# A change to a kernel

A Trainium2 kernel in raw Bass. Each change is traced through the code before it is run; then its result is given, and at the end why.

## The inputs

The reference program's inputs, by name, type and shape:

~~~text
x: float32 [32, 64, 1024]
itok_B_0_15: int32 [32]
itok_B_0_2: int32 [32]
itok_B_3_7: int32 [32]
L0_cond_weights: float32 [16, 64, 64]
L1_cond_weights: float32 [16, 64, 64]
L2_cond_W: float32 [1024, 1024]
L2_cond_lora_A: float32 [5, 1024, 32]
L2_cond_lora_B_w: float32 [1024, 32]
L3_cond_weight: float32 [8, 1024, 1024]
~~~

## The kernel

This version passes the check below. Parts that the changes do not touch are left out, as marked.

~~~python
import contextlib
import numpy as np
import concourse.bass as bass
from concourse import mybir
F32 = mybir.dt.float32
F32R = mybir.dt.float32r
I32 = mybir.dt.int32
ALU = mybir.AluOpType
ACT = mybir.ActivationFunctionType
AX = mybir.AxisListType
P = 128
B, T, D = 32, 64, 1024
NC_, NL, R, NA = 16, 5, 32, 8
KT = D // P
PAIRS = B // 2
CH = 4
CT = B * T // CH
CB = B // CH
CP = PAIRS // CH
SLOTS = B // 2 + NA // 2
SURE = B // 2
RAW = 4
RING = 12
UNIT = 2 * D
HALF = KT // 2
WARM = 26
BATCH0, BATCH1, SINGLE = (0, 5), (5, 5), (10, 1)
LOAD_A, LOAD_B = (11, 1), (12, 1)
THIS = (13, 4)
PLACE_A, PLACE_B, NEXT_A = (17, 2), (19, 2), (21, 2)
NEXT_B = PLACE_A
MORE = (23, 1)
WORD = 24
N_SLOTS, N_ACTIVE, ADAPTER = 0, 1, 2
HEAD = 16
C_E, C_S, C_B = 0, NA, NA + SLOTS
C_SIZE = C_B + B
def constants():
    small = np.zeros((1, C_SIZE), np.float32)
    small[0, C_E:C_E + NA] = np.arange(NA)
    small[0, C_S:C_S + SLOTS] = np.arange(SLOTS)
    small[0, C_B:C_B + B] = np.arange(B)
    before = np.tril(np.ones((B, B), np.float32), -1).reshape(1, B * B)
    eye = np.concatenate([np.eye(P), np.concatenate([np.eye(T)] * 2)], axis=1).astype(np.float32)
    return small, before, eye
def build(nc, xt, indices, w0t, w1, wt, lora_a, lora_b, w3t, small_c, before_c, eye_c, out):
    at = [1152]
    def sb(name, shape, dtype, offset=None):
        size = 4 * int(np.prod(shape[1:]))
        if offset is None:
            offset = at[0]
            at[0] += (size + 31) // 32 * 32
        return nc.alloc_sbuf_tensor_at(name, shape, dtype, offset=offset)
# ... lines 54 to 58 left out
    stage = sb("stage", [P, 2, D], F32)
    st = sb("st", [P, 2, 2, P], F32R)
# ... lines 61 to 77 left out
    before = xT[0:1, 1, 2 * CT:4 * CT]
# ... lines 79 to 81 left out
    def unit(g, part):
        return ring[:, g * UNIT + part * D:g * UNIT + (part + 1) * D]
    ps = [nc.alloc_psum_tensor(f"ps{i}", [P, 2, 512], F32) for i in range(4)]
    ps_low = ps[2]
    l2_banks = [ps[i][:, j, :] for i in (0, 1, 3) for j in range(2)]
    NB = len(l2_banks)
    def ps_l2(c, o):
        return l2_banks[(KT * c + o) % NB]
    def acc(i):
        return ps[(1, 3)[i % 2]]
    mixed_ps = [ps[0], ps[2]]
    sem = {}
    def s(name):
        if name not in sem:
            sem[name] = nc.alloc_semaphore(name)
        return sem[name]
    def x3_split(slot, k, start, n):
        at_slot = 2 * P * (slot % 2) + start
        return aT[:, 0, k, at_slot:at_slot + n]
    def r_tile(h):
        return aT[:, 1, 2 * h:2 * h + 2, :].rearrange("p k n -> p (k n)")
    tab = aT[:, 1, HALF:KT, :].rearrange("p k (c n) -> p (k c) n", n=P)
    def in_two(ap):
        return ap.rearrange("p (q n) -> p q n", q=2)
    def adapter_raw(t):
        return in_two(raw[:, t % RAW, :])
    def adapter_loaded(t, n):
        return s(f"raw{t % RAW}"), n * 32 + 16 * (t // RAW + 2)
    def w_unit(u):
        return u // 2, u % 2
    def w_raw(u):
        return half_w(raw[:, u, :] if u < RAW else late(u))
    def wait_w(eng, u):
        eng.wait_ge(s(f"raw{u}") if u < RAW else s(f"w_raw{u}"), 16)
    def wait_x(eng, c, k):
        if c == 0:
            eng.wait_ge(s(f"x0_{k}"), 16)
        else:
            eng.wait_ge(s(f"x_in{c}"), 32)
    def low_parts_of(part):
        return ps_low[:, :, :].rearrange("p a (j t n) -> p (a j) t n", t=2, n=P)[:, :, part, :]
    def of_batch(ap, h):
        return ap.rearrange("p (j h n) -> p j h n", h=2, n=T)[:, :, h, :]
    def a_raw_of(b):
        return a_raw[:, b % CB, :], s(f"a_raw{b % CB}"), 16 * (b // CB + 1)
    def w_diagonals(u):
        q, h = w_unit(u)
        return [k for k in (2 * q, 2 * q + 1) if k // HALF == h]
    def w_dst(u, part):
        q, h = w_unit(u)
        v = ring[:, :].rearrange("p (g t n) -> p g t n", t=2, n=D)
        return v[:, HALF * h:HALF * (h + 1), part, 256 * q:256 * (q + 1)]
    def slot_word(eng, slot):
        return eng.value_load(plan[0:1, HEAD + slot:HEAD + slot + 1], min_val=0, max_val=2 ** WORD - 1)
    def get(word, field):
        return (word >> field[0]) & (2 ** field[1] - 1)
    def batches(word):
        return [get(word, BATCH0), get(word, BATCH1)]
    def ring_place(eng, word, field):
        return nc.s_assert_within(eng.snap(get(word, field) * (HALF * UNIT)), 0, (RING - HALF) * UNIT)
    def head(eng, i, lo, hi):
        return eng.value_load(plan[0:1, i:i + 1], min_val=lo, max_val=hi)
    BEFORE3 = 8 * CH
    with nc.Block() as block:
        @block.sync
        def _(sp):
            xv = xt.rearrange("(k p) n -> p k n", p=P)
            wv = wt.rearrange("(k p) o -> p k o", p=P)
            def load_w(u):
                q, h = w_unit(u)
                sp.dma_start(w_raw(u), wv[:, HALF * h:HALF * (h + 1), 256 * q:256 * (q + 1)])\
                  .then_inc(s(f"raw{u}") if u < RAW else s(f"w_raw{u}"), 16)
            def load_x0(k):
                sp.dma_start(xT[:, k, 0:CT], xv[:, k, 0:CT]).then_inc(s(f"x0_{k}"), 16)
            def load_x(c):
                for h in range(2):
                    ks = slice(HALF * h, HALF * (h + 1))
                    sp.dma_start(xT[:, ks, CT * c:CT * (c + 1)], xv[:, ks, CT * c:CT * (c + 1)]).then_inc(s(f"x_in{c}"), 16)
            def load_a(b):
                if b >= CB:
                    sp.wait_ge(s("a_lo"), b - CB + 1)
                dst, loaded, _ = a_raw_of(b)
                l = sp.value_load(toks[0:1, 1, b:b + 1], min_val=0, max_val=NL - 1)
                sp.dma_start(dst, lora_a[bass.ds(l, 1), :, :].rearrange("a p n -> p (a n)")).then_inc(loaded, 16)
            sp.dma_start(w1_s, w1).then_inc(s("w1"), 16)
            sp.dma_start(w0_s, w0t).then_inc(s("w0"), 16)
# ... lines 168 to 176 left out
            for b in range(CB):
                load_a(b)
            sp.wait_ge(s("w_lo"), 1)
            sp.dma_start(b_raw, lora_b).then_inc(s("b_raw"), 16)
            for u in range(RAW, KT):
# ... lines 182 to 185 left out
            for b in range(CB, 3 * CB):
                load_a(b)
            sp.wait_ge(s("w_lo"), KT)
            sp.wait_ge(s("plan"), 1)
            load_x(2)
# ... lines 191 to 193 left out
            def load_adapter(n, t0):
                e = sp.value_load(plan[0:1, bass.ds(n + ADAPTER, 1)], min_val=0, max_val=NA - 1)
                for t in range(t0, t0 + HALF):
                    sp.wait_ge(s("w_lo"), n * KT + (t + KT - RAW + 1))
                    src = w3t[bass.ds(e, 1), t * P:(t + 1) * P, :].rearrange("a p (q n) -> p (a q) n", q=2)
                    sp.dma_start(adapter_raw(t), src).then_inc(s(f"raw{t % RAW}"), 16)
            def first_adapters(k, t0):
                e = head(sp, ADAPTER + k, 0, NA - 1)
                for t in range(t0, t0 + HALF):
                    sp.wait_ge(s("w_lo"), KT * k + t + KT - RAW + 1)
                    src = w3t[bass.ds(e, 1), t * P:(t + 1) * P, :].rearrange("a p (q n) -> p (a q) n", q=2)
                    sp.dma_start(adapter_raw(t), src).then_inc(s(f"raw{t % RAW}"), 16)
            def store(i, word):
                rows, single = batches(word), get(word, SINGLE)
                sp.wait_ge(s("staged"), 2 * (i + 1))
                with sp.If(single < 1):
                    for h in range(2):
                        sp.dma_start(out[bass.ds(rows[h], 1), :, :].rearrange("a t d -> (a t) d"),
                                     stage[h * T:(h + 1) * T, i % 2, :]).then_inc(s(f"stored{i}"), 16)
                with sp.If(single > 0):
                    for t in range(0, T, T // 2):
                        sp.dma_start(out[bass.ds(rows[0], 1), t:t + T // 2, :].rearrange("a t d -> (a t) d"),
                                     stage[t:t + T // 2, i % 2, :]).then_inc(s(f"stored{i}"), 16)
            n_slots, n_active = head(sp, N_SLOTS, SURE, SLOTS), head(sp, N_ACTIVE, 1, NA)
            sp.wait_ge(s("b_split"), 2)
            first_adapters(0, 0)
            first_adapters(0, HALF)
            with sp.If(n_active > 1):
                first_adapters(1, 0)
            def step(i, earlier):
                word = slot_word(sp, i)
                with sp.If(get(word, LOAD_A) > 0):
                    load_adapter(sp.snap(get(word, THIS)), HALF)
                with sp.If(get(word, MORE) > 0):
                    load_adapter(sp.snap(get(word, THIS) + 1), 0)
                if i:
                    store(i - 1, earlier)
                return word
            word = None
            for i in range(SURE):
                word = step(i, word)
            with contextlib.ExitStack() as nested:
                for i in range(SURE, SLOTS):
                    with sp.If(n_slots == i):
                        store(i - 1, word)
                    nested.enter_context(sp.If(n_slots > i))
                    word = step(i, word)
                store(SLOTS - 1, word)
            for i in range(SLOTS):
                if i < SURE:
                    sp.wait_ge(s(f"stored{i}"), 32)
                else:
                    with sp.If(n_slots > i):
                        sp.wait_ge(s(f"stored{i}"), 32)
        @block.gpsimd
        def _(pool):
            pool.memset(st[:, :, :, :].bitcast(F32), 0.0).then_inc(s("zeroed"), 1)
            pool.wait_ge(s("zeroed"), 1)
            pool.wait_ge(s("eye"), 16)
            as_f32 = lambda ap: ap.bitcast(F32)
            def adapter_eyes(t0, n):
                for t in range(t0, t0 + HALF):
                    pool.wait_ge(*adapter_loaded(t, n))
                    q, col = divmod(P * t, D // 2)
                    dst = adapter_raw(t)[:, q, col:col + P]
                    pool.tensor_tensor(dst, dst, eye[:, 0:P], ALU.add).then_inc(s("a_eye"), 1)
            def slot_lo(i, word, tiles=(0, KT)):
                which = batches(word)
                ks = slice(*tiles)
                before_it = 2 * i + 2 if i else 2 * (tiles[0] // HALF)
                for h in range(2):
                    pool.wait_ge(s("s_hi"), before_it + h + 1)
                    pool.tensor_tensor(x3_split(i, ks, P + h * T, T), xT[:, ks, bass.ds(which[h] * T, T)],
                                       as_f32(x3_split(i, ks, h * T, T)), ALU.subtract).then_inc(s("s_lo"), 1)
            def mixers(i, word):
                if i >= 2:
                    pool.wait_ge(s("mixed"), i - 1)
                elif i == 0:
                    pool.wait_ge(s("tab_lo"), 1)
                for h, b in enumerate(batches(word)):
                    c = pool.value_load(toks[0:1, 0, bass.ds(b, 1)], min_val=0, max_val=NC_ - 1)
                    own = slice(h * T, (h + 1) * T)
                    if i or h:
                        pool.wait_ge(s("st"), 4 * i + 2 * h)
                    pool.tensor_copy(st[:, i % 2, h, 0:T], as_f32(tab[:, bass.ds(c, 1), 0:T])).then_inc(s("st"), 1)
                    pool.wait_ge(s("st"), 4 * i + 2 * h + 1)
                    pool.tensor_copy(st[own, i % 2, h, T:P], as_f32(tab[own, bass.ds(c, 1), T:P])).then_inc(s("st"), 1)
                pool.wait_ge(s("st"), 4 * (i + 1))
            adapter_eyes(0, 0)
            word = slot_word(pool, 0)
# ... lines 284 to 287 left out
            def step(i, earlier, word):
                following = slot_word(pool, i + 1) if i + 1 < SLOTS else None
                if i + 1 < SURE:
                    slot_lo(i + 1, following)
                elif i + 1 < SLOTS:
                    with pool.If(n_slots > i + 1):
                        slot_lo(i + 1, following)
                if i == 0:
                    with pool.If(n_active > 1):
                        adapter_eyes(0, 1)
                mixers(i, word)
                for w in ([], [earlier, word])[i] if i < 2 else [word]:
                    with pool.If(get(w, LOAD_A) > 0):
                        adapter_eyes(HALF, pool.snap(get(w, THIS)))
                    with pool.If(get(w, MORE) > 0):
                        adapter_eyes(0, pool.snap(get(w, THIS) + 1))
                return word, following
# ... lines 305 to 312 left out
        def _(act):
            act.dma_start(eye[:, :], eye_c).then_inc(s("eye"), 16)
            act.dma_start(toks[:, :, :], indices).then_inc(s("toks"), 16)
            def w_hi(u):
                if w_diagonals(u):
                    act.wait_ge(s("w_eye"), sum(len(w_diagonals(v)) for v in range(u + 1)))
                else:
                    wait_w(act, u)
                act.activation(w_dst(u, 0), w_raw(u), ACT.Copy)\
                   .then_inc(s("w_hi"), 1)
            def a_hi(c, k):
                wait_x(act, c, k)
                if c:
                    act.wait_ge(s("steps"), KT * (c - 1) + k + 1)
                act.activation(aT[:, 0, k, :], xT[:, k, CT * c:CT * (c + 1)], ACT.Copy).then_inc(s("x_hi"), 1)
            def lora_hi(b):
                src, loaded, value = a_raw_of(b)
                act.wait_ge(loaded, value)
                act.wait_ge(s("low"), b // CB)
                act.activation(a_sel[:, b % CB // 2, :, b % 2, 0, :],
                               src.rearrange("p (k r) -> p k r", r=R), ACT.Copy).then_inc(s("a_hi"), 1)
            def low_out(c):
                act.wait_ge(s("low"), c + 1)
                act.activation(low[:, :].rearrange("p (j n) -> p j n", n=P), low_parts_of(1), ACT.Copy).then_inc(s("low_cols"), 1)
                act.wait_ge(s("low_sum"), c + 1)
                act.wait_ge(s("steps"), KT * c)
                for h, src, dst, n in ((0, 0, 0, 2), (1, 2, 2, 1), (1, 2, 0, 2), (0, 0, 3, 1), (1, 2, 3, 1)):
                    act.activation(of_batch(low_split[R * dst:R * (dst + n), :], h),
                                   of_batch(low[R * src:R * (src + n), :], h), ACT.Copy).then_inc(s("low_hi"), 1)
            def l2_out(c, o):
                if o < KT - 1:
                    act.wait_ge(s("l2"), (KT - 1) * c + o + 1)
                else:
                    act.wait_ge(s("steps"), KT * (c + 1))
                act.activation(xT[:, o, CT * c:CT * (c + 1)], ps_l2(c, o), ACT.Copy).then_inc(s("x3"), 1)
            w_hi(0)
            for k in range(HALF):
# ... lines 350 to 354 left out
            for h in range(2):
                act.activation(mix_tab[:, 512 * h:512 * (h + 1)], ps_low[:, h, :], ACT.Copy).then_inc(s("mix_tab"), 1)
            w_hi(2)
            w_hi(3)
            for b in range(CB):
                lora_hi(b)
            act.wait_ge(s("b_raw"), 16)
            act.activation(b_split[:, :], b_raw, ACT.Copy, scale=0.5).then_inc(s("b_split"), 1)
            def adapter_hi(t, dst, count8):
                act.wait_ge(s("a_eye"), count8 + (t + 1))
                act.activation(dst, adapter_raw(t), ACT.Copy).then_inc(s("w_hi"), 1)
            for c in range(CH):
                low_out(c)
# ... lines 368 to 385 left out
                if c + 1 < CH:
                    l2_out(c, KT - 1)
            def slot_hi(i, word, tiles=(0, KT)):
                which = batches(word)
                ks = slice(*tiles)
                act.wait_ge(s("steps"), BEFORE3 + (KT * (i - 1) if i else tiles[1] - KT))
                for h in range(2):
                    act.activation(x3_split(i, ks, h * T, T), xT[:, ks, bass.ds(which[h] * T, T)], ACT.Copy).then_inc(s("s_hi"), 1)
            def rows_hi(i):
                act.wait_ge(s("steps"), BEFORE3 + KT * (i + 1))
                if i:
                    act.wait_ge(s("mixed"), i)
                for h in range(2):
                    own = slice(h * T, (h + 1) * T)
                    act.activation(r_tile(h)[own, :], acc(i)[own, :, :].rearrange("p a n -> p (a n)"), ACT.Copy)\
                       .then_inc(s("r_hi"), 1)
            def mixed_cols(i, word):
                single = get(word, SINGLE)
                act.wait_ge(s("mixed"), i + 1)
                if i >= 2:
                    act.wait_ge(s(f"stored{i - 2}"), 32)
                with act.If(single < 1):
                    for h in range(2):
                        own, other = slice(h * T, (h + 1) * T), slice((1 - h) * T, (2 - h) * T)
                        act.activation(stage[own, i % 2, :], mixed_ps[h][other, :, :].rearrange("p a n -> p (a n)"), ACT.Copy)\
                           .then_inc(s("cols"), 1)
                with act.If(single > 0):
                    for n in range(2):
                        act.activation(stage[0:T, i % 2, 512 * n:512 * (n + 1)], mixed_ps[0][T:P, n, :], ACT.Copy)\
                           .then_inc(s("cols"), 1)
            act.wait_ge(s("plan"), 1)
            act.wait_ge(s("x3"), KT * CH - 1)
            word = slot_word(act, 0)
            slot_hi(0, word, (0, HALF))
            l2_out(CH - 1, KT - 1)
            act.wait_ge(s("x3"), KT * CH)
            slot_hi(0, word, (HALF, KT))
            for t in range(HALF, KT):
                adapter_hi(t, in_two(unit(t - HALF, 0)), 0)
                if t == HALF + 1:
                    slot_hi(1, slot_word(act, 1))
            act.activation(tab[:, :, 0:T], mix_tab.rearrange("p (c n) -> p c n", n=T), ACT.Copy).then_inc(s("tab_hi"), 1)
            n_slots = head(act, N_SLOTS, SURE, SLOTS)
            def adapter_part(i, word, flag, place, tiles):
                with act.If(get(word, flag) > 0):
                    count8 = act.snap(get(word, THIS) * KT)
                    off = ring_place(act, word, place)
                    for t in range(*tiles):
                        done = KT * (i - 1) + t + HALF + 1 if t < HALF else KT * i + t - HALF + 1
                        act.wait_ge(s("steps"), BEFORE3 + done)
                        adapter_hi(t, in_two(ring[:, bass.ds(off + t % HALF * UNIT, D)]), count8)
            def step(i, earlier, word):
                following = slot_word(act, i + 1) if i + 1 < SLOTS else None
                if i:
                    rows_hi(i - 1)
                if 0 < i < SURE - 1:
                    slot_hi(i + 1, following)
                elif i and i + 1 < SLOTS:
                    with act.If(n_slots > i + 1):
                        slot_hi(i + 1, following)
                if i == 1:
                    adapter_part(0, earlier, LOAD_A, NEXT_A, (0, HALF))
                    adapter_part(0, earlier, LOAD_B, NEXT_B, (HALF, KT))
                if i:
                    adapter_part(i, word, LOAD_A, NEXT_A, (0, HALF))
                    adapter_part(i, word, LOAD_B, NEXT_B, (HALF, KT))
                    mixed_cols(i - 1, earlier)
                return word, following
            def last(i, word):
                rows_hi(i)
                mixed_cols(i, word)
            earlier = None
            for i in range(SURE):
                earlier, word = step(i, earlier, word)
            with contextlib.ExitStack() as nested:
                for i in range(SURE, SLOTS):
                    with act.If(n_slots == i):
                        last(i - 1, earlier)
                    nested.enter_context(act.If(n_slots > i))
                    earlier, word = step(i, earlier, word)
                last(SLOTS - 1, earlier)
        @block.vector
        def _(dve):
# ... lines 469 to 472 left out
            v = w1_s.rearrange("p (c n) -> p c n", n=T)
            dve.tensor_tensor(v, v, eye[:, P:P + T].unsqueeze(1).to_broadcast([P, half, T]), ALU.add).then_inc(s("w01i"), 1)
            dve.wait_ge(s("w0"), 16)
            dve.tensor_tensor(w0_twice, w0_s.rearrange("p (c n) -> p c n", n=T).unsqueeze(2).to_broadcast([P, half, 2, T]),
                              eye[:, P:P + T].unsqueeze(1).unsqueeze(1).to_broadcast([P, half, 2, T]), ALU.add)\
               .then_inc(s("w01i"), 1)
            def w_eye(u):
                if w_diagonals(u):
                    wait_w(dve, u)
                q, h = w_unit(u)
                for k in w_diagonals(u):
                    dst = w_raw(u)[:, k - HALF * h, (k - 2 * q) * P:(k - 2 * q + 1) * P]
                    dve.tensor_tensor(dst, dst, eye[:, 0:P], ALU.add).then_inc(s("w_eye"), 1)
            def w_lo(u):
                dve.wait_ge(s("w_hi"), u + 1)
                dve.tensor_tensor(w_dst(u, 1), w_raw(u), as_f32(w_dst(u, 0)), ALU.subtract).then_inc(s("w_lo"), 1)
            def w_pair(u):
                w_eye(u)
                w_eye(u + 1)
                w_lo(u)
                w_lo(u + 1)
            def a_lo(c, k):
                dve.wait_ge(s("x_hi"), KT * c + k + 1)
                dve.tensor_tensor(aT[:, 1, k, :], xT[:, k, CT * c:CT * (c + 1)], as_f32(aT[:, 0, k, :]), ALU.subtract)\
                   .then_inc(s("x_lo"), 1)
            def lora_lo(b):
                dve.wait_ge(s("a_hi"), b + 1)
                v = a_sel[:, b % CB // 2, :, b % 2, :, :]
                dve.tensor_tensor(v[:, :, 1, :], a_raw_of(b)[0].rearrange("p (k r) -> p k r", r=R),
                                  as_f32(v[:, :, 0, :]), ALU.subtract).then_inc(s("a_lo"), 1)
            def low_parts(c):
                v = low[:, :].rearrange("p (j n) -> p j n", n=P)
                dve.wait_ge(s("low_cols"), c + 1)
                dve.tensor_tensor(v, low_parts_of(0), v, ALU.add).then_inc(s("low_sum"), 1)
                for h, src in ((0, 0), (1, 2)):
                    dve.wait_ge(s("low_hi"), 5 * c + h + 1)
                    rows = slice(R * src, R * (src + 1))
                    dve.tensor_tensor(of_batch(low_split[2 * R:3 * R, :], h), of_batch(low[rows, :], h),
                                      as_f32(of_batch(low_split[rows, :], h)), ALU.subtract).then_inc(s("low_lo"), 1)
            def make_plan():
                steps = []
                def do(emit, *args):
                    steps.append((emit, args))
                used = [C_SIZE]
                def cells(n):
                    used[0] += n
                    assert used[0] <= D
                    return small[:, used[0] - n:used[0]]
                def rows(ap, n, m):
                    return ap.unsqueeze(1).to_broadcast([1, n, m])
                def cols(ap, n, m):
                    return ap.unsqueeze(2).to_broadcast([1, n, m])
                def grid(i, n, m):
                    return tmp[i][:, 0:n * m].rearrange("o (n m) -> o n m", m=m)
                def tt(dst, a, b, op):
                    do(dve.tensor_tensor, dst, a, b, op)
                def ts(dst, a, k1, op1, k2=None, op2=None):
                    do(dve.tensor_scalar, dst, a, k1, k2, *((op1,) if op2 is None else (op1, op2)))
                def total(dst, src):
                    do(dve.reduce_sum, dst, src, AX.X)
                def weighted(dst, g, weights, n, m, spare=1):
                    tt(grid(spare, n, m), g, weights, ALU.mult)
                    total(dst, grid(spare, n, m))
# ... lines 536 to 562 left out
                S = SLOTS
# ... lines 564 to 592 left out
                def put(field, src, factor=1.0):
                    do(dve.scalar_tensor_tensor, word, src, factor * 2.0 ** field[0], word, ALU.mult, ALU.add)
# ... lines 595 to 621 left out
                return steps
            def take(steps, done, n):
                for emit, args in steps[done:done + n]:
                    dve.wait_ge(s("chain"), done)
                    done += 1
                    emit(*args).then_inc(s("plan" if done == len(steps) else "chain"), 1)
                return done
            w_eye(0)
# ... lines 630 to 640 left out
            dve.scalar_tensor_tensor(b_split[3 * R:, :], b_raw[3 * R:, :], 0.5, as_f32(b_split[3 * R:, :]),
                                     ALU.mult, ALU.subtract).then_inc(s("b_split"), 1)
            def adapter_lo(tiles, n, unit_of):
                for t in range(*tiles):
                    dve.wait_ge(s("w_hi"), n * KT + (KT + t + 1))
                    dve.tensor_tensor(in_two(unit_of(t, 1)), adapter_raw(t), as_f32(in_two(unit_of(t, 0))), ALU.subtract)\
                       .then_inc(s("w_lo"), 1)
            steps, done = make_plan(), 0
            for c in range(CH):
# ... lines 650 to 668 left out
            n_slots = head(dve, N_SLOTS, SURE, SLOTS)
            def rows_lo(i):
                for h in range(2):
                    own, other = slice(h * T, (h + 1) * T), slice((1 - h) * T, (2 - h) * T)
                    dve.wait_ge(s("r_hi"), 2 * i + h + 1)
                    dve.tensor_tensor(r_tile(h)[other, :], acc(i)[own, :, :].rearrange("p a n -> p (a n)"),
                                      as_f32(r_tile(h)[own, :]), ALU.subtract).then_inc(s("r_lo"), 1)
            def mixed_sum(i, word):
                single = get(word, SINGLE)
                with dve.If(single < 1):
                    for h in range(2):
                        own = slice(h * T, (h + 1) * T)
                        dve.wait_ge(s("cols"), 2 * i + h + 1)
                        dst = stage[own, i % 2, :]
                        dve.tensor_tensor(dst, mixed_ps[h][own, :, :].rearrange("p a n -> p (a n)"), dst, ALU.add)\
                           .then_inc(s("staged"), 1)
                with dve.If(single > 0):
                    for n in range(2):
                        dve.wait_ge(s("cols"), 2 * i + n + 1)
                        dst = stage[0:T, i % 2, 512 * n:512 * (n + 1)]
                        dve.tensor_tensor(dst, mixed_ps[0][0:T, n, :], dst, ALU.add).then_inc(s("staged"), 1)
            def adapter_part(word, flag, place, tiles):
                with dve.If(get(word, flag) > 0):
                    n = dve.snap(get(word, THIS))
                    off = ring_place(dve, word, place)
                    adapter_lo(tiles, n, lambda t, part: ring[:, bass.ds(off + t % HALF * UNIT + part * D, D)])
            def step(i, earlier, word):
                following = slot_word(dve, i + 1) if i + 1 < SLOTS else None
                if i:
                    rows_lo(i - 1)
                if i == 1:
                    adapter_part(earlier, LOAD_A, NEXT_A, (0, HALF))
                    adapter_part(earlier, LOAD_B, NEXT_B, (HALF, KT))
                if i:
                    adapter_part(word, LOAD_A, NEXT_A, (0, HALF))
                    adapter_part(word, LOAD_B, NEXT_B, (HALF, KT))
                    mixed_sum(i - 1, earlier)
                return word, following
            def last(i, word):
                rows_lo(i)
                mixed_sum(i, word)
            earlier, word = None, slot_word(dve, 0)
            for i in range(SURE):
                earlier, word = step(i, earlier, word)
            with contextlib.ExitStack() as nested:
                for i in range(SURE, SLOTS):
                    with dve.If(n_slots == i):
                        last(i - 1, earlier)
                    nested.enter_context(dve.If(n_slots > i))
                    earlier, word = step(i, earlier, word)
                last(SLOTS - 1, earlier)
        @block.tensor
        def _(pe):
# ... lines 722 to 725 left out
            for g in range(2):
                rows = slice(g * T, (g + 1) * T)
                for c in range(NC_ // 2):
                    last = pe.matmul(ps_low[:, g, T * c:T * (c + 1)],
                                     w0_twice[rows, c, :, :].rearrange("p h n -> p (h n)"),
                                     w1_s[rows, T * c:T * (c + 1)], start=True, stop=True)
                last.then_inc(s("mm"), 1)
            def main(c, o, start, stop, tiles=(0, KT)):
                dst = ps_l2(c, o)
                if start and tiles[0] == 0:
                    place_free(c, o)
                for k in range(*tiles):
                    if c == 0 and o % 2 == 0 and k % HALF == 0:
                        pe.wait_ge(s("w_lo"), 2 * (o // 2) + k // HALF + 1)
                    if o == 0:
                        pe.wait_ge(s("x_lo"), KT * c + k + 1)
# ... lines 742 to 745 left out
                    if o == KT - 1:
                        last.then_inc(s("steps"), 1)
                return last
            def place_free(c, o):
                n = KT * c + o
                if n >= NB:
                    pe.wait_ge(s("x3"), n - NB + 1)
            def low_rank(c):
                if c:
                    pe.wait_ge(s("low_sum"), c)
                else:
                    pe.wait_ge(s("mix_tab"), 2)
                for j in range(CP):
                    pe.wait_ge(s("a_lo"), CB * c + 2 * (j + 1))
                    for k in range(KT):
                        last = pe.matmul(ps_low[:, j // 2, 2 * P * (j % 2):2 * P * (j % 2 + 1)],
                                         a_sel[:, j, k, :, :, :].rearrange("p h t r -> p (h t r)"),
                                         aT[:, :, k, P * j:P * (j + 1)], start=(k == 0), stop=(k == KT - 1))
                last.then_inc(s("low"), 1)
            def delta(c, o, start, stop):
                if start:
                    place_free(c, o)
                return pe.matmul(ps_l2(c, o), b_split[:, P * o:P * (o + 1)], low_split[:, :], start=start, stop=stop)
            for c in range(CH):
# ... lines 770 to 781 left out
                for o in range(3):
                    delta(c, o, False, True).then_inc(s("l2"), 1)
                for o in range(3, KT):
                    last = delta(c, o, True, False)
                    if c == CH - 1 and o == KT - 1:
                        last.then_inc(s("delta"), 1)
                    last = main(c, o, False, True)
                    if o < KT - 1:
                        last.then_inc(s("l2"), 1)
            def slot_record(i):
                word = slot_word(pe, i)
                return (pe.snap(get(word, THIS) * KT), [ring_place(pe, word, f) for f in (PLACE_A, PLACE_B)],
                        get(word, SINGLE))
            def products(i, mine, passes, half):
                count8, offs, _ = mine
                for k in range(HALF * half, HALF * (half + 1)):
                    if i == 0 and k == HALF:
                        pe.wait_ge(s("s_lo"), 4)
                    pe.wait_ge(s("w_lo"), count8 + (k + 1))
                    off = offs[half] + (k % HALF) * UNIT
                    for j, (start, part) in enumerate(passes):
                        for n in range(2):
                            last = pe.matmul(acc(i)[:, n, :], x3_split(i, k, start, P),
                                             ring[:, bass.ds(off + (part * D + n * 512), 512)],
                                             start=(k == 0 and j == 0),
                                             stop=(k == KT - 1 and j == len(passes) - 1))
                    last.then_inc(s("steps"), 1)
            def mix(i, single):
                pe.wait_ge(s("st"), 4 * (i + 1))
                pe.wait_ge(s("r_lo"), 2 * (i + 1))
                if i:
                    pe.wait_ge(s("staged"), 2 * i)
                def product(h, dst, start, stop):
                    for n in range(2):
                        last = pe.matmul(dst[:, n, :], st[:, i % 2, h, :], r_tile(h)[:, 512 * n:512 * (n + 1)],
                                         start=start, stop=stop)
                    return last
                with pe.If(single < 1):
                    product(0, mixed_ps[0], True, True)
                    product(1, mixed_ps[1], True, True).then_inc(s("mixed"), 1)
                with pe.If(single > 0):
                    product(0, mixed_ps[0], True, False)
                    product(1, mixed_ps[0], False, True).then_inc(s("mixed"), 1)
            def slot(i, earlier, mine):
                pe.wait_ge(s("s_lo"), 2 * i + 4 if i else 2)
                if i >= 2:
                    pe.wait_ge(s("r_lo"), 2 * (i - 1))
                for half in range(2):
                    with pe.If(mine[2] < 1):
                        products(i, mine, ((0, 0), (0, 1), (P, 0)), half)
                    with pe.If(mine[2] > 0):
                        products(i, mine, ((T, 0), (T, 1)), half)
                    if half == 0 and i + 1 < SLOTS:
                        following = slot_record(i + 1)
                    if i and half == 0:
                        mix(i - 1, earlier[2])
                return mine, following if i + 1 < SLOTS else None
            pe.wait_ge(s("plan"), 1)
            n_slots = head(pe, N_SLOTS, SURE, SLOTS)
            earlier, mine = None, slot_record(0)
            for i in range(SURE):
                earlier, mine = slot(i, earlier, mine)
            with contextlib.ExitStack() as nested:
                for i in range(SURE, SLOTS):
                    with pe.If(n_slots == i):
                        mix(i - 1, earlier[2])
                    nested.enter_context(pe.If(n_slots > i))
                    earlier, mine = slot(i, earlier, mine)
                mix(SLOTS - 1, earlier[2])
_OUT = (B, T, D)
def kernel(x, itok_B_0_15, itok_B_0_2, itok_B_3_7, L0_cond_weights, L1_cond_weights, L2_cond_W,
           L2_cond_lora_A, L2_cond_lora_B_w, L3_cond_weight):
    import concourse.bacc as bacc
    from concourse.bass_utils import run_bass_kernel_spmd
    lay = np.ascontiguousarray
    small, before, eye = constants()
    w0 = np.asarray(L0_cond_weights).transpose(2, 0, 1)
    w1 = np.asarray(L1_cond_weights).transpose(1, 0, 2)
    la = np.asarray(L2_cond_lora_A).reshape(NL, KT, P, R).transpose(0, 2, 1, 3)
    lb = np.asarray(L2_cond_lora_B_w).transpose(1, 0)
    arrays = {
        "xt": lay(np.asarray(x).reshape(B * T, D).T),
        "indices": lay(np.stack([np.asarray(i) for i in (itok_B_0_15, itok_B_0_2, itok_B_3_7)]).reshape(1, 3, B)),
        "w0t": lay(w0.reshape(T, 2, D // 2).transpose(1, 0, 2).reshape(P, D // 2)),
        "w1": lay(w1.reshape(T, 2, D // 2).transpose(1, 0, 2).reshape(P, D // 2)),
        "wt": lay(np.asarray(L2_cond_W).transpose(1, 0)),
        "lora_a": lay(la.reshape(NL, P, KT * R)),
        "lora_b": lay(np.concatenate([lb] * (P // R), axis=0)),
        "w3t": lay(np.asarray(L3_cond_weight).transpose(0, 2, 1)),
        "small_c": small, "before_c": before, "eye_c": eye,
    }
    nc = bacc.Bacc("TRN2", target_bir_lowering=False, num_devices=1, dynamic_dma_scratch_size=1024)
    args = {n: nc.dram_tensor(n, a.shape, mybir.dt.from_np(a.dtype), kind="ExternalInput").ap() for n, a in arrays.items()}
    args["out"] = nc.dram_tensor("out", _OUT, F32, kind="ExternalOutput").ap()
    build(nc, **args)
    return run_bass_kernel_spmd(nc, [arrays], core_ids=[0]).results[0]["out"]
~~~

## The check

Each version is built for the chip and then run in the instruction-level simulator with its race detector on. The run must end, and the outputs must be finite and agree with the reference within bounds. A version can fail by a data race, a semaphore race, a deadlock, NaN or inf, wrong values, a read of memory that it has not written, or a refusal by the build. The simulator fills memory that was never written with NaN and refuses most reads of bytes that still belong to an earlier tile.

## Change 1, to the kernel above

~~~diff
--- before.py
+++ after.py
@@ -19,6 +19,7 @@
 CP = PAIRS // CH
 SLOTS = B // 2 + NA // 2
 SURE = B // 2
+ENDS = SURE - 1
 RAW = 4
 RING = 12
 UNIT = 2 * D
@@ -30,6 +31,7 @@
 PLACE_A, PLACE_B, NEXT_A = (17, 2), (19, 2), (21, 2)
 NEXT_B = PLACE_A
 MORE = (23, 1)
+MIX_AT = 6
 WORD = 24
 N_SLOTS, N_ACTIVE, ADAPTER = 0, 1, 2
 HEAD = 16
@@ -142,6 +144,8 @@
     def head(eng, i, lo, hi):
         return eng.value_load(plan[0:1, i:i + 1], min_val=lo, max_val=hi)
     BEFORE3 = 8 * CH
+    def out_half(row, n):
+        return out[bass.ds(row, 1), :, 512 * n:512 * (n + 1)].rearrange("a t d -> (a t) d")
     with nc.Block() as block:
         @block.sync
         def _(sp):
@@ -214,6 +218,15 @@
                     for t in range(0, T, T // 2):
                         sp.dma_start(out[bass.ds(rows[0], 1), t:t + T // 2, :].rearrange("a t d -> (a t) d"),
                                      stage[t:t + T // 2, i % 2, :]).then_inc(s(f"stored{i}"), 16)
+            def store_last(i, word):
+                rows, single = batches(word), get(word, SINGLE)
+                with sp.If(single < 1):
+                    for n in range(2):
+                        sp.wait_ge(s("end_staged"), 2 * n + 1)
+                        sp.dma_start(out_half(rows[0], n), stage[0:T, i % 2, 512 * n:512 * (n + 1)]).then_inc(s("end"), 16)
+                with sp.If(single > 0):
+                    sp.wait_ge(s("end_staged"), 1)
+                    sp.dma_start(out_half(rows[0], 0), stage[0:T, i % 2, 0:512]).then_inc(s("end"), 16)
             n_slots, n_active = head(sp, N_SLOTS, SURE, SLOTS), head(sp, N_ACTIVE, 1, NA)
             sp.wait_ge(s("b_split"), 2)
             first_adapters(0, 0)
@@ -235,16 +248,17 @@
             with contextlib.ExitStack() as nested:
                 for i in range(SURE, SLOTS):
                     with sp.If(n_slots == i):
-                        store(i - 1, word)
+                        store_last(i - 1, word)
                     nested.enter_context(sp.If(n_slots > i))
                     word = step(i, word)
-                store(SLOTS - 1, word)
-            for i in range(SLOTS):
-                if i < SURE:
+                store_last(SLOTS - 1, word)
+            for i in range(SLOTS - 1):
+                if i < SURE - 1:
                     sp.wait_ge(s(f"stored{i}"), 32)
                 else:
-                    with sp.If(n_slots > i):
+                    with sp.If(n_slots > i + 1):
                         sp.wait_ge(s(f"stored{i}"), 32)
+            sp.wait_ge(s("end"), 32)
         @block.gpsimd
         def _(pool):
             pool.memset(st[:, :, :, :].bitcast(F32), 0.0).then_inc(s("zeroed"), 1)
@@ -452,8 +466,33 @@
                     mixed_cols(i - 1, earlier)
                 return word, following
             def last(i, word):
-                rows_hi(i)
-                mixed_cols(i, word)
+                rows, single = batches(word), get(word, SINGLE)
+                if i:
+                    act.wait_ge(s("mixed"), i)
+                for n in range(2):
+                    act.wait_ge(s("left"), i - ENDS + 1) if n == 0 else act.wait_ge(s("steps"), BEFORE3 + KT * (i + 1))
+                    for h in range(2):
+                        own = slice(h * T, (h + 1) * T)
+                        act.activation(r_tile(h)[own, 512 * n:512 * (n + 1)], acc(i)[own, n, :], ACT.Copy).then_inc(s("end_hi"), 1)
+                    if n == 0:
+                        last_cols(i, single, 0)
+                last_cols(i, single, 1)
+                with act.If(single < 1):
+                    for n in range(2):
+                        act.wait_ge(s("end_staged"), 2 * n + 2)
+                        act.dma_start(out_half(rows[1], n), stage[T:P, i % 2, 512 * n:512 * (n + 1)]).then_inc(s("end"), 16)
+                with act.If(single > 0):
+                    act.wait_ge(s("end_staged"), 2)
+                    act.dma_start(out_half(rows[0], 1), stage[0:T, i % 2, 512:1024]).then_inc(s("end"), 16)
+            def last_cols(i, single, n):
+                cols = slice(512 * n, 512 * (n + 1))
+                act.wait_ge(s("end_mixed"), n + 1)
+                with act.If(single < 1):
+                    for h in range(2):
+                        own, other = slice(h * T, (h + 1) * T), slice((1 - h) * T, (2 - h) * T)
+                        act.activation(stage[own, i % 2, cols], mixed_ps[h][other, n, :], ACT.Copy).then_inc(s("end_cols"), 1)
+                with act.If(single > 0):
+                    act.activation(stage[0:T, i % 2, cols], mixed_ps[0][T:P, n, :], ACT.Copy).then_inc(s("end_cols"), 1)
             earlier = None
             for i in range(SURE):
                 earlier, word = step(i, earlier, word)
@@ -705,8 +744,29 @@
                     mixed_sum(i - 1, earlier)
                 return word, following
             def last(i, word):
-                rows_lo(i)
-                mixed_sum(i, word)
+                single = get(word, SINGLE)
+                for n in range(2):
+                    cols = slice(512 * n, 512 * (n + 1))
+                    for h in range(2):
+                        own, other = slice(h * T, (h + 1) * T), slice((1 - h) * T, (2 - h) * T)
+                        dve.wait_ge(s("end_hi"), 2 * n + h + 1)
+                        dve.tensor_tensor(r_tile(h)[other, cols], acc(i)[own, n, :], as_f32(r_tile(h)[own, cols]),
+                                          ALU.subtract).then_inc(s("end_lo"), 1)
+                    if n == 0:
+                        last_sum(i, single, 0)
+                last_sum(i, single, 1)
+            def last_sum(i, single, n):
+                cols = slice(512 * n, 512 * (n + 1))
+                with dve.If(single < 1):
+                    for h in range(2):
+                        own = slice(h * T, (h + 1) * T)
+                        dve.wait_ge(s("end_cols"), 2 * n + h + 1)
+                        dst = stage[own, i % 2, cols]
+                        dve.tensor_tensor(dst, mixed_ps[h][own, n, :], dst, ALU.add).then_inc(s("end_staged"), 1)
+                with dve.If(single > 0):
+                    dve.wait_ge(s("end_cols"), n + 1)
+                    dst = stage[0:T, i % 2, cols]
+                    dve.tensor_tensor(dst, mixed_ps[0][0:T, n, :], dst, ALU.add).then_inc(s("end_staged"), 1)
             earlier, word = None, slot_word(dve, 0)
             for i in range(SURE):
                 earlier, word = step(i, earlier, word)
@@ -792,50 +852,77 @@
                 word = slot_word(pe, i)
                 return (pe.snap(get(word, THIS) * KT), [ring_place(pe, word, f) for f in (PLACE_A, PLACE_B)],
                         get(word, SINGLE))
-            def products(i, mine, passes, half):
+            def products(i, mine, passes, tiles, ns, first):
                 count8, offs, _ = mine
-                for k in range(HALF * half, HALF * (half + 1)):
+                for k in range(*tiles):
                     if i == 0 and k == HALF:
                         pe.wait_ge(s("s_lo"), 4)
-                    pe.wait_ge(s("w_lo"), count8 + (k + 1))
-                    off = offs[half] + (k % HALF) * UNIT
+                    if first:
+                        pe.wait_ge(s("w_lo"), count8 + (k + 1))
+                    off = offs[k // HALF] + (k % HALF) * UNIT
                     for j, (start, part) in enumerate(passes):
-                        for n in range(2):
+                        for n in ns:
                             last = pe.matmul(acc(i)[:, n, :], x3_split(i, k, start, P),
                                              ring[:, bass.ds(off + (part * D + n * 512), 512)],
                                              start=(k == 0 and j == 0),
                                              stop=(k == KT - 1 and j == len(passes) - 1))
-                    last.then_inc(s("steps"), 1)
+                    if ns[-1] == 1:
+                        last.then_inc(s("steps"), 1)
+                    elif k == KT - 1:
+                        last.then_inc(s("left"), 1)
+            def slot_part(i, mine, tiles, ns, first):
+                with pe.If(mine[2] < 1):
+                    products(i, mine, ((0, 0), (0, 1), (P, 0)), tiles, ns, first)
+                with pe.If(mine[2] > 0):
+                    products(i, mine, ((T, 0), (T, 1)), tiles, ns, first)
             def mix(i, single):
                 pe.wait_ge(s("st"), 4 * (i + 1))
                 pe.wait_ge(s("r_lo"), 2 * (i + 1))
                 if i:
                     pe.wait_ge(s("staged"), 2 * i)
-                def product(h, dst, start, stop):
-                    for n in range(2):
-                        last = pe.matmul(dst[:, n, :], st[:, i % 2, h, :], r_tile(h)[:, 512 * n:512 * (n + 1)],
-                                         start=start, stop=stop)
-                    return last
                 with pe.If(single < 1):
-                    product(0, mixed_ps[0], True, True)
-                    product(1, mixed_ps[1], True, True).then_inc(s("mixed"), 1)
+                    mixed(i, 0, 0, True, True, (0, 1))
+                    mixed(i, 1, 1, True, True, (0, 1)).then_inc(s("mixed"), 1)
                 with pe.If(single > 0):
-                    product(0, mixed_ps[0], True, False)
-                    product(1, mixed_ps[0], False, True).then_inc(s("mixed"), 1)
+                    mixed(i, 0, 0, True, False, (0, 1))
+                    mixed(i, 1, 0, False, True, (0, 1)).then_inc(s("mixed"), 1)
+            def mixed(i, h, dst, start, stop, ns):
+                for n in ns:
+                    last = pe.matmul(mixed_ps[dst][:, n, :], st[:, i % 2, h, :], r_tile(h)[:, 512 * n:512 * (n + 1)],
+                                     start=start, stop=stop)
+                return last
+            def mix_last(i, single, n):
+                if n == 0:
+                    pe.wait_ge(s("st"), 4 * (i + 1))
+                    pe.wait_ge(s("staged"), 2 * i)
+                pe.wait_ge(s("end_lo"), 2 * n + 2)
+                with pe.If(single < 1):
+                    mixed(i, 0, 0, True, True, (n,))
+                    mixed(i, 1, 1, True, True, (n,)).then_inc(s("end_mixed"), 1)
+                with pe.If(single > 0):
+                    mixed(i, 0, 0, True, False, (n,))
+                    mixed(i, 1, 0, False, True, (n,)).then_inc(s("end_mixed"), 1)
             def slot(i, earlier, mine):
                 pe.wait_ge(s("s_lo"), 2 * i + 4 if i else 2)
                 if i >= 2:
                     pe.wait_ge(s("r_lo"), 2 * (i - 1))
-                for half in range(2):
-                    with pe.If(mine[2] < 1):
-                        products(i, mine, ((0, 0), (0, 1), (P, 0)), half)
-                    with pe.If(mine[2] > 0):
-                        products(i, mine, ((T, 0), (T, 1)), half)
-                    if half == 0 and i + 1 < SLOTS:
+                following = None
+                if i < ENDS:
+                    slot_part(i, mine, (0, HALF), (0, 1), True)
+                    following = slot_record(i + 1)
+                    if i:
+                        mix(i - 1, earlier[2])
+                    slot_part(i, mine, (HALF, KT), (0, 1), True)
+                else:
+                    slot_part(i, mine, (0, KT), (0,), True)
+                    if i + 1 < SLOTS:
                         following = slot_record(i + 1)
-                    if i and half == 0:
-                        mix(i - 1, earlier[2])
-                return mine, following if i + 1 < SLOTS else None
+                    mix(i - 1, earlier[2])
+                    slot_part(i, mine, (0, MIX_AT), (1,), False)
+                    with pe.If(n_slots == i + 1):
+                        mix_last(i, mine[2], 0)
+                    slot_part(i, mine, (MIX_AT, KT), (1,), False)
+                return mine, following
             pe.wait_ge(s("plan"), 1)
             n_slots = head(pe, N_SLOTS, SURE, SLOTS)
             earlier, mine = None, slot_record(0)
@@ -844,10 +931,10 @@
             with contextlib.ExitStack() as nested:
                 for i in range(SURE, SLOTS):
                     with pe.If(n_slots == i):
-                        mix(i - 1, earlier[2])
+                        mix_last(i - 1, earlier[2], 1)
                     nested.enter_context(pe.If(n_slots > i))
                     earlier, mine = slot(i, earlier, mine)
-                mix(SLOTS - 1, earlier[2])
+                mix_last(SLOTS - 1, earlier[2], 1)
 _OUT = (B, T, D)
 def kernel(x, itok_B_0_15, itok_B_0_2, itok_B_3_7, L0_cond_weights, L1_cond_weights, L2_cond_W,
            L2_cond_lora_A, L2_cond_lora_B_w, L3_cond_weight):
~~~

### Trace

1. Hunks in order.
- Constants: `ENDS` = 15, `MIX_AT` = 6. `out_half` is a DRAM view of 64 rows by 512 columns.
- sync: `store_last` replaces `store` for the last slot and uses `end_staged` and `end`. The closing waits change to `stored{i}` for all but the last slot, plus `end` >= 32.
- scalar: `last` is rewritten around `left`, `end_hi`, `end_mixed`, `end_cols` and `end_staged`. It touches `r_tile`, `stage` and `mixed_ps`, and issues DMAs.
- vector: `last` and `last_sum` are rewritten per 512-column half, with `end_lo` and `end_staged`.
- tensor: `products` takes `tiles, ns, first`. Slots 15 and up run n=0 over all k, then `mix(i-1)`, then n=1 with `mix_last(i, .., 0)` inserted after k=5. The tail calls `mix_last(.., 1)`.

2. Does the tensor count on `steps` still hold? For i < 15 each k increments once, since `ns[-1] == 1`. For i = 15 the n=0 pass gives no `steps` and one `left` at k=7. The n=1 pass gives 6 + 2 = 8 `steps`. The total is BEFORE3 + KT*(i+1), as before. `left` is 1 after slot 15 and 2 after slot 16, so `i - ENDS + 1` matches. Closed.

3. Can ring bytes be overwritten between the two passes of slot 15? The loader of a B half waits `KT * i + t - HALF + 1`, which is 121..124 for i=15. Those counts come from the n=1 pass, after both reads of tile t-HALF. The A half waits on slot 14's k = 4..7. The n=1 pass needs no `w_lo` wait, because the n=0 pass already waited for all eight tiles. Closed.

4. Can the later `steps` deadlock slot 15 or above?
- The n=0 pass needs w_lo for all eight tiles of its own adapter. Those loads sit in step i-1 or earlier and wait at most for `steps` of slot i-1, k=3.
- `mix(i-1)` needs `r_lo` 2i from `rows_hi(i-1)`, which waits KT*i, and `staged` 2(i-1) from step i-1.
- `mix_last(i, .., 0)` waits `staged` 2i. That comes from `mixed_sum(i-1)`, which needs `mixed_cols(i-1)`, which follows the B load at `steps` k=3 of slot i. MIX_AT = 6 puts six `steps` before it, so this is satisfied.
- `end_lo` >= 2 needs scalar's `last`: `mixed` >= i (given by `mix(i-1)`) and `left`, both earlier on the tensor queue.

No cycle appears.

5. Do the PSUM banks collide? During the n=1 products, scalar and vector read `acc(i)[own, 0, :]`, bank 0 of the pair, while the tensor engine writes bank 1. They are different banks. `mix_last(.., 0)` writes bank 0 of ps[0] and ps[2] after `staged` 2i, when both readers of slot i-1 are finished. `mix_last(.., 1)` writes bank 1 while bank 0 is read. Scalar reads `[other]`, and vector reads `[own]` of the same h after `end_cols`; the partition halves lie in different quadrants. The PSUM rule keys collisions on bank and quadrant, so these are clean.

6. Is `r_tile` free? Scalar waits `mixed` >= i, which follows the last read in `mix(i-1)`. Vector's writes follow `end_hi`, which follows that wait. n=0 columns are read by the mix after `end_lo` 2, and n=1 after 4. Closed by `pe.wait_ge(s("end_lo"), 2 * n + 2)`.

7. Is `stage[.., i % 2, ..]` free when `last_cols` writes it? The removed call `mixed_cols(i, word)` carried `act.wait_ge(s(f"stored{i - 2}"), 32)`. Take n_slots = 16, so the last slot is i=15 and uses stage half 1.
- Half 1 was last read by `store(13, ..)`, DMAs issued by sync in step 14, incrementing `stored13`.
- Scalar's waits before its new write are: in `step(15)`, `rows_hi(14)` waits `steps` 152 and `mixed` 14, and `mixed_cols(14)` waits `mixed` 15 and `stored12` (half 0); in `last`, `mixed` 15, `left` 1, then `end_mixed` 1. None names `stored13`.

Could another chain imply it? `end_mixed` comes from the tensor engine after `st` 64, `staged` 30 and `end_lo` 2. `staged` 30 comes from vector's `mixed_sum(14)`, which rests on `cols` 30 and so on `stored12`. `st` comes from gpsimd, which waits on `mixed` and never on `stored`. `left` and `steps` rest on `w_lo` and `s_lo`. Adapter loads issued by sync do not wait for a store to complete, and sync issues none between `store(13, ..)` and `store_last`; the DMA skill page says that only the full completion count shows a transfer is done. Sync waits `stored13` only in its closing loop, after issuing `store_last`, and nothing there feeds back to scalar.

So `act.activation(stage[own, 1, 0:512], ...)` is unordered with the DMA that still may read `stage[.., 1, ..]` for slot 13. For n_slots = 18 the same holds with i=17 and `stored15`. The single branch writes `stage[0:T, i % 2, cols]` and has the same gap. The missing edge exists on every run.

8. Are the closing semaphores right? With a single last slot, sync issues one DMA and scalar one: `end` reaches 32. With a pair, sync issues two and scalar two: 64 in all, while sync waits `end` >= 32. Increments of four DMAs on two queues can meet that wait in any mix, so any of the four output blocks may not have fully landed. Whether the last slot is a pair depends on the inputs and on `make_plan`, partly left out. This is a second possible fault, later in the run.

9. Operands of the remaining new accesses: scalar may issue DMAs, every new slice is fp32 or the existing `F32R` tile, each matmul output is 512 wide in one bank, and `end_staged` orders each output DMA after its sums (values 1 and 3 for rows[0], 2 and 4 for rows[1]). Nothing is refused here, and the values would be right under usual timing.

10. Weighing: the overwrite of `stage` without `stored{i-2}` is certain as an unordered pair, and it comes before the closing `end` wait. The short `end` count is conditional and would be a semaphore matter. The forecast is that the detector reports a data race on `stage` between scalar's write in `last_cols` and the output DMA of slot i-2.

Verdict before the run: it fails with a data race (chance of passing: 5 in 100).

### Result

The version failed with a data race.

~~~text
RaceCondition: Single-core race (core 0)
WRITE(stage_53) without proper synchronization with prior op READ(stage_53) that updates stored14 to 16, but this WRITE only waited on stored14 >= 0. The prior op is SDMA packets on HWDGE queue of SP (qSPDynamicHW) engines 0,1,2,3,4,5,6,7,8,9,10,11,12,13,14,15 (#127 on engine 0).
Prior Instruction I-3440 :  SP DMACopy out=[dt.float32@out_set:R[SP_tmp_3438][[1024, 64], [1, 1024]], R64[SP_bcreg1_lo:SP_bcreg1_hi]] in=[dt.float32@stage_53_set:[[2048, 64], [1, 1024]], R64[SP_bcreg1_lo:SP_bcreg1_hi]] queue=qSPDynamicHW mode=Copy oob_is_err=True cce_op=AluOpType.bypass single_packet=False ant_dge_precooked=False  update:S[stored14]+=16
Current Instruction I-10990 : ACT Activation out=[dt.float32@stage_53_set:[[2048, 64], [1, 512]]] in=[dt.float32@ps0_set+65536:[[1024, 64], [1, 512]], 0, 1, 0] func=ActivationFunctionType.Copy  update:S[end_cols]++1
~~~

## Trying a fix

Step 7 found this: with `n_slots` 17 the last slot is 16, so `last_cols` writes stage half 0 while `store(14)` may still read it; hence `stored14 >= 0` against 16. The wait for `stored{i-2}` returns in `last_cols`. Step 8's short `end` count is mended too.

~~~diff
--- before.py
+++ after.py
@@ -225,7 +225,9 @@
                         sp.wait_ge(s("end_staged"), 2 * n + 1)
                         sp.dma_start(out_half(rows[0], n), stage[0:T, i % 2, 512 * n:512 * (n + 1)]).then_inc(s("end"), 16)
+                    sp.wait_ge(s("end"), 64)
                 with sp.If(single > 0):
                     sp.wait_ge(s("end_staged"), 1)
                     sp.dma_start(out_half(rows[0], 0), stage[0:T, i % 2, 0:512]).then_inc(s("end"), 16)
+                    sp.wait_ge(s("end"), 32)
             n_slots, n_active = head(sp, N_SLOTS, SURE, SLOTS), head(sp, N_ACTIVE, 1, NA)
             sp.wait_ge(s("b_split"), 2)
@@ -259,5 +261,4 @@
                     with sp.If(n_slots > i + 1):
                         sp.wait_ge(s(f"stored{i}"), 32)
-            sp.wait_ge(s("end"), 32)
         @block.gpsimd
         def _(pool):
@@ -488,4 +489,5 @@
                 cols = slice(512 * n, 512 * (n + 1))
                 act.wait_ge(s("end_mixed"), n + 1)
+                act.wait_ge(s(f"stored{i - 2}"), 32)
                 with act.If(single < 1):
                     for h in range(2):
~~~

Both stage writers of the last slot now follow the full count of `stored{i-2}`: scalar directly, vector through `end_cols`. Sync issues `store(i-2)` one step before the last, so the wait should not deadlock. The `end` waits count four DMAs for a pair and two for a single, and every increment is counted. The remaining risk is another fault in the split last slot that this race hid. Chance of passing: 88 in 100.

The patched version passed the check.

The patched version passed, which confirms the restored order on `stage`; it was not run on a chip. The patch cures the fault and keeps the split last slot. The wait at n = 1 adds nothing after n = 0, so a wait under `if n == 0:` in `last_cols` would do as well. The `end` hunks rest on the count of DMAs, since no run tested them alone.

## Why change 1 failed

The old `last` called `mixed_cols(i, word)`, whose `act.wait_ge(s(f"stored{i - 2}"), 32)` protected these bytes. The deciding rule is in the Trainium skill's page "DMA: Bandwidth & Descriptors": only the full completion count shows that a DMA is done. The missing order exists on a chip too: a late DMA could store slot 16's data in slot 14's rows. Whether timing exposes it was not run.

The trace in hindsight. The forecast was right. Step 7 decided it: it found that the removed call carried `stored{i - 2}` and searched the other wait chains for a substitute. Its worked example is i=15 with `stored13`; the run met the same gap one slot later.

Step 7's statement about gpsimd rests partly on left-out lines, and step 8 leaves the pair question to `make_plan`. The first result settles the missing order on `stage`. It does not show step 8's second fault. The code supports that fault: four DMAs give 64 against a wait of 32. The patched version mends both at once, so its pass does not prove the second fault apart from the first.

To carry over. When new code replaces a call, list every wait inside the removed call and find, for each, what still gives the order that it gave. Where the wait kept a buffer from being written while a DMA reads it, the substitute must show that this DMA has finished reading, as its full completion count does.
